# A change to a kernel

A Trainium2 kernel in raw Bass. Each change is traced through the code before it is run; then its result is given, and at the end why.

## The inputs

From the reference program:

~~~python
kernel_name = 'mk_gnn_preln_d2_gnn_r64_2385e5'
~~~

The reference program's inputs, by name, type and shape:

~~~text
x: float32 [50000, 96]
src: int32 [12500]
dst: int32 [12500]
edge_attr_96: float32 [12500, 96]
L0_gnn_W_self: float32 [96, 96]
L0_gnn_W_neigh: float32 [96, 96]
L0_gnn_b: float32 [96]
L1_gnn_W_edge: float32 [96, 96]
L1_gnn_b_edge: float32 [96]
L1_gnn_eps: float32 []
L1_gnn_W1: float32 [96, 96]
L1_gnn_b1: float32 [96]
L1_gnn_W2: float32 [96, 96]
L1_gnn_b2: float32 [96]
~~~

## The kernel

This version passes the check below. Parts that the changes do not touch are left out, as marked.

~~~python
from collections import Counter
from contextlib import ExitStack, contextmanager
import numpy as np
import concourse.bass as bass
from concourse import mybir
N_NODES = 50000
N_EDGES = 12500
H = 96
LN_EPS = 1e-5
P = 128
LAST_ACT = range(5)
RING = 4
ACT_TILES = ((), (), (0, 1), (2, 3), (4, 5), (6, 7))
OWN_TILES = (8, 9)
HALF = 5
UNIT = 2 * HALF
COLS = HALF * P
K1 = H + 1
PAIRS = -(-N_NODES // (UNIT * P))
ROWS = N_NODES // (P * UNIT) * UNIT
SLOTS = -(-N_EDGES // (UNIT * P)) * UNIT * P
ETILES = SLOTS // P
EUNITS = ETILES // UNIT
CHUNKS = 2 * EUNITS
FULL_ROWS = N_EDGES // P
REST = N_EDGES - FULL_ROWS * P
MAP_ROWS = 80
BIG = 1 << 17
f32, bf16, i32 = mybir.dt.float32, mybir.dt.bfloat16, mybir.dt.int32
ALU = mybir.AluOpType
ACT = mybir.ActivationFunctionType
class Tally:
    def __init__(self):
        self.base, self.now, self.per, self.i = Counter(), Counter(), {}, None
    def at(self, name, k=1):
        fixed = self.base[name] + self.now[name] + k
        if self.i is None or not self.per.get(name):
            return fixed
        return self.i * self.per[name] + fixed
    def take(self, name, n=1):
        value = self.at(name)
        self.now[name] += n
        return value
    @contextmanager
    def loop(self, engine, times, per):
        self.base.update(self.now)
        self.now.clear()
        with engine.Fori(0, times) as i:
            self.i, self.per = i, per
            yield i
            for name, n in self.now.items():
                assert n == per.get(name, 0), (name, n, per.get(name))
        self.i, self.per = None, {}
        self.now.clear()
        for name, n in per.items():
            self.base[name] += n * times
LN_TICKS = 12
RSQRT_MAGIC = float(0x5F1FFFF9 - (1 << 22) - (1 << 30))
RSQRT_K, RSQRT_C = 0.703952253, 0.703952253 * 2.38924456
N1_LAST = 2 * PAIRS
F2_LAST = 2 * PAIRS
SIDES = 2 * EUNITS
def build(nc, x, src, dst, edge_attr, w_self, w_neigh, b_self, w_edge, b_edge, eps, w1, b1, w2, b2, out):
    slot_of_node = nc.dram_tensor("slot_of_node", (N_NODES, 1), i32, kind="Internal").ap()
    x_slots = nc.dram_tensor("x_slots", (2 * EUNITS, P, UNIT * H), f32, kind="Internal").ap()
    table = [nc.dram_tensor(f"neigh_table{l}", (SLOTS, H), f32, kind="Internal").ap() for l in range(3)]
    edge_rows = nc.dram_tensor("edge_rows", (SLOTS, H), f32, kind="Internal").ap()
    cont_rows = nc.dram_tensor("cont_rows", (SLOTS,), bf16, kind="Internal").ap()
    with ExitStack() as ctx:
        def sb(name, shape, dt=f32):
            return ctx.enter_context(nc.sbuf_tensor(name, shape, dt))
        def sem(name):
            return ctx.enter_context(nc.semaphore(name))
        ident = sb("ident", [P, P])
        w_raw = sb("w_raw", [H, 5, H])
        WS = sb("WS", [K1, K1])
        WN = sb("WN", [K1, K1])
        WE = sb("WE", [K1, H])
        W1 = sb("W1", [K1, H])
        W1S = sb("W1S", [K1, H])
        W2 = sb("W2", [K1, H])
# ... lines 82 to 93 left out
        R = sb("R", [P, RING, UNIT, H])
        z1 = sb("z1", [P, UNIT, K1])
        z2 = sb("z2", [P, UNIT, K1])
# ... lines 97 to 100 left out
        gb = sb("gb", [K1, COLS])
        state = sb("state", [K1, 2 * SLOTS])
        same = sb("same", [K1, SLOTS], bf16)
        xg = sb("xg", [P, 2, UNIT, H])
        G = sb("G", [P, 2, HALF, H])
        T = sb("T", [P, 2, HALF, H])
        S = sb("S", [K1, 2, COLS])
# ... lines 108 to 115 left out
        F = {f"F{k}": ctx.enter_context(nc.psum_tensor(f"F{k}", [P, 1024], f32)) for k in range(3)}
        Nb = {f"N{k}": ctx.enter_context(nc.psum_tensor(f"N{k}", [P, 512], f32)) for k in range(2)}
        full = {k: sem(f"{k}_full") for k in (*F, *Nb)}
        done = {k: sem(f"{k}_done") for k in (*F, *Nb)}
        z_full = {k: sem(f"{k}_full") for k in ("z1", "z2")}
        z2_act = sem("z2_act")
        shift_ready = sem("shift_ready")
        ln_tick = sem("ln_tick")
        x_in = [sem(f"x_in{b}") for b in range(RING)]
# ... lines 125 to 136 left out
        scanned = sem("scanned")
        deg_done = sem("deg_done")
        t_full = sem("t_full")
        t_out = [sem(f"t_out{u}") for u in range(2)]
# ... lines 141 to 160 left out
        def node_rows(t, pair):
            own = t[0:P * ROWS, :].rearrange("(p r) f -> p r f", p=P)
            return own[:, bass.ds(pair * UNIT, UNIT), :]
        def last_rows(t):
            return t[N_NODES - P * UNIT:N_NODES, :].rearrange("(p r) f -> p r f", p=P)
        def slot_rows(t, chunk):
            return t[bass.ds(chunk * COLS, COLS), :].rearrange("(t p) f -> p t f", p=P)
        block = ctx.enter_context(nc.Block())
        @block.sync
        def _(sp):
# ... lines 171 to 183 left out
            for q in range(1, RING):
                sp.dma_start(R[:, q], node_rows(x, q)).then_inc(x_in[q], 16)
            sp.wait_ge(consts_dve, 3)
            for m, b in ((WS, b_self), (WE, b_edge), (W1, b1), (W1S, b1), (W2, b2)):
# ... lines 188 to 198 left out
            sp.dma_start(same[:, 1:SLOTS], cont_rows[0:SLOTS - 1].rearrange("(a e) -> a e", a=1)
                         .broadcast_to([K1, SLOTS - 1])).then_inc(same_ready, 16)
            def nodes(i, k, load=True, sage=True, last=False, slots=False):
                if load:
                    sp.wait_ge(y_out[k], 16 * (i + 1))
                    rows = last_rows(x) if last else node_rows(x, 4 * i + 4 + k)
                    sp.dma_start(R[:, k], rows).then_inc(x_in[k], 16)
                t.take("N1", int(sage))
                sp.wait_ge(done["N1"], t.take("N1") + 1)
                b = (k + 1) % RING
                if last and not load:
                    for j in range(RING):
                        sp.wait_ge(y_out[j], 16 * (PAIRS // RING - (j == b)))
                rows = last_rows(out) if last and not load else node_rows(out, 4 * i + 1 + k)
                sp.dma_start(rows, R[:, b]).then_inc(y_out[b], 16)
                if slots:
                    u = k % 2
                    sp.wait_ge(xg_in[u], 16 * UNIT * (2 * i + k // 2 + 1))
                    sp.dma_start(x_slots[bass.ds(4 * i + k, 1), :, :].rearrange("a p c -> (a p) c"),
                                 xg[:, u].rearrange("p t f -> p (t f)")).then_inc(xg_out[u], 16)
            t.take("N1")
            nodes(-1, 3, load=False)
            TURNS = PAIRS // RING - 1
            with t.loop(sp, SIDES // RING, {"N1": 8}) as i:
                for k in range(RING):
                    nodes(i, k, slots=True)
            with t.loop(sp, TURNS - 1 - SIDES // RING, {"N1": 8}) as i:
                for k in range(RING):
                    nodes(i + SIDES // RING, k)
            for k in range(RING):
                nodes(TURNS - 1, k, last=k == RING - 1)
            nodes(TURNS, 0, load=False)
            nodes(TURNS, 1, load=False)
            nodes(TURNS, 2, load=False, sage=False, last=True)
            for l in range(3):
                with t.loop(sp, EUNITS, {"T": 2}) as i:
                    for u in range(2):
                        sp.wait_ge(t_full, t.take("T"))
                        sp.dma_start(slot_rows(table[l], 2 * i + u), T[:, u]).then_inc(t_out[u], 16)
            sp.wait_ge(t_out[0], 16 * 3 * EUNITS)
            sp.wait_ge(t_out[1], 16 * 3 * EUNITS)
            sp.wait_ge(xg_out[0], 16 * EUNITS)
            sp.wait_ge(xg_out[1], 16 * EUNITS)
            sp.wait_ge(edges_copied, 32)
            def last_loads(turn, u, n1=None):
                if n1 is not None:
                    sp.wait_ge(done["N1"], n1)
                for k, j in ((0, turn), (1, turn + EUNITS)):
                    sp.dma_start(xg[:, u, k * HALF:(k + 1) * HALF, :].rearrange("p t f -> p (t f)"),
                                 x_slots[bass.ds(j, 1), :, u * HALF * H:(u + 1) * HALF * H]
                                 .rearrange("a p c -> (a p) c")).then_inc(e_in[u], 16)
                sp.dma_start(T[:, u], slot_rows(table[2], 2 * turn + u)).then_inc(e_in[u], 16)
                if n1 is not None:
                    sp.wait_ge(full["F2"], F2_LAST + 1 + 2 * (2 * turn + u - 2))
                sp.dma_start(er[:, u], slot_rows(edge_rows, 2 * turn + u)).then_inc(e_in[u], 16)
            last_loads(0, 0)
            last_loads(0, 1)
# ... lines 256 to 263 left out
        def _(pool):
# ... lines 265 to 272 left out
            pool.wait_ge(consts_pool, 4)
            def order():
                pool.sem_inc(pool_order, 1)
            def copy_indices(to, of):
                pool.tensor_copy(to, of).then_inc(idx_copied, 1)
                pool.wait_ge(idx_copied, t.take("copy"))
                order()
            def map_unit(unit, u, first):
                if not first:
                    pool.wait_ge(map_in[u], 16 * UNIT * t.at("map", 0))
# ... lines 283 to 289 left out
            def map_lookup(unit, u):
                copy_indices(iring[:, u], x_idx[:, bass.ds(unit * UNIT, UNIT)])
                for k in range(UNIT):
                    pool.indirect_dma_start(
                        out=qring[:, u, k:k + 1], out_offset=None, in_=slot_of_node,
                        in_offset=bass.IndirectOffsetOnAxis(ap=iring[:, u, k:k + 1], axis=0),
                        bounds_check=N_NODES - 1, oob_is_err=False).then_inc(q_in[u], 16)
# ... lines 297 to 337 left out
            def neighbours(l, c, u, use):
                pool.wait_ge(g_zero[u], use)
                order()
                copy_indices(iring[:, u, 0:HALF], q_idx[:, bass.ds(c * HALF, HALF)])
                for k in range(HALF):
                    pool.indirect_dma_start(
                        out=G[:, u, k, :], out_offset=None, in_=table[l],
                        in_offset=bass.IndirectOffsetOnAxis(ap=iring[:, u, k:k + 1], axis=0),
                        bounds_check=SLOTS - 1, oob_is_err=False).then_inc(g_in[u], 16)
# ... lines 347 to 372 left out
            def gather(c, use):
                neighbours(2, c, use[1], 2 * EUNITS + use[0] + 1)
# ... lines 375 to 388 left out
        def _(pe):
            t = Tally()
            def claim(name):
                pe.wait_ge(done[name], t.at(name))
            def fill(name, last):
                last.then_inc(full[name], 1)
                t.take(name)
            def transposes(name, z):
                for k in range(HALF):
                    last = nc.tensor.transpose(F[name][0:z.shape[2], k * P:(k + 1) * P], z[:, k, :], ident[:])
                fill(name, last)
            def wide(name, w, h, rows, more=()):
                for lo, n in ((0, 512), (512, COLS - 512)):
                    tiles = [k for k in range(HALF) if lo <= k * P < lo + n] if more else []
                    last = nc.tensor.matmul(F[name][0:rows, lo:lo + n], w, h[:, lo:lo + n] if not callable(h)
                                            else h(lo, n), start=True, stop=True)
                    for k in tiles:
                        last = nc.tensor.matmul(F[name][0:H, k * P:(k + 1) * P], more[k], ident[:],
                                                start=False, stop=True, skip_group_check=True)
                fill(name, last)
            def tall(name, h, w, width, rows=None):
                if rows is not None:
                    nc.tensor.matmul(Nb[name][:, 0:HALF * width], ident[:], rows.rearrange("p t f -> p (t f)"),
                                     start=True, stop=True)
                for k in range(HALF):
                    last = nc.tensor.matmul(Nb[name][:, k * width:(k + 1) * width], h[:, k * P:(k + 1) * P], w,
                                            start=rows is None, stop=True, skip_group_check=rows is not None)
                fill(name, last)
            pe.wait_ge(consts_pool, 3)
            pe.wait_ge(loaded_w, 16 * 5)
            claim("F0")
            for n in range(5):
                last = nc.tensor.transpose(F["F0"][0:H, n * H:(n + 1) * H], w_raw[:, n, :],
                                           ident[0:H, 0:H])
            fill("F0", last)
            pe.wait_ge(rows_ready, 1)
            claim("N0")
            for k in range(3):
                last = nc.tensor.transpose(Nb["N0"][:, k * ETILES:(k + 1) * ETILES], rows_f[:, k, :],
                                           ident[0:ETILES, 0:ETILES])
            fill("N0", last)
            pe.wait_ge(weights_sb, 1)
            pe.wait_ge(loaded_b, 16 * 6)
            pe.wait_ge(consts_dve, 3)
            def nodes(first, second, slots=False):
                if first:
                    pe.wait_ge(z_full["z1"], t.take("z1"))
                    claim("F0")
                    transposes("F0", z1[:, 0:HALF, :])
                    claim("F1")
                    transposes("F1", z1[:, HALF:UNIT, :])
                    for _ in range(2):
                        claim("F0")
                        wide("F0", WS[:], ha, K1)
                        claim("F1")
                        wide("F1", WS[:], hb, K1)
                    claim("F0")
                    claim("N0")
                    tall("N0", ha, WS[:, 0:H], H)
                if second:
                    pe.wait_ge(z2_act, t.at("z2"))
                    pe.wait_ge(z_full["z2"], t.at("z2"))
                    t.take("z2")
                    claim("F2")
                    transposes("F2", z2[:, 0:HALF, :])
                claim("F1")
                if first:
                    claim("N1")
                    tall("N1", hb, WS[:, 0:H], H)
                if second:
                    transposes("F1", z2[:, HALF:UNIT, :])
                    claim("F2")
                    wide("F2", W1S[:], ga, H)
                    if slots:
                        pe.wait_ge(zg_full, t.take("zg"))
                        transposes("F0", zx[:, 0:HALF, :])
                    claim("F1")
                    wide("F1", W1S[:], gb, H)
                    claim("F2")
                    claim("N0")
                    tall("N0", ga, W2[:], H)
                    if slots:
                        claim("F0")
                        transposes("F0", zx[:, HALF:UNIT, :])
                    claim("F1")
                    claim("N1")
                    tall("N1", gb, W2[:], H)
            nodes(True, False)
            nodes(True, True)
            nodes(True, True)
            per = {"F0": 6, "F1": 10, "F2": 4, "N0": 4, "N1": 4, "z1": 2, "z2": 2}
            with t.loop(pe, SIDES // 2, {**per, "F0": 10, "zg": 2}):
                nodes(True, True, slots=True)
                nodes(True, True, slots=True)
            with t.loop(pe, (PAIRS - SIDES - 4) // 2, per):
                nodes(True, True)
                nodes(True, True)
            nodes(True, True)
            nodes(False, True)
            def columns(side, c):
                return lambda lo, n: state[:, bass.ds(side * SLOTS + c * COLS + lo, n)]
            def layer_step(l, turn, u, a, b, f):
                c = 2 * turn + u
                if a and l:
                    pe.wait_ge(g_in[u], 16 * HALF * (EUNITS * (l - 1) + turn + 1))
                    claim("F0")
                    wide("F0", WS[:], columns(0, c), K1, [G[:, u, k, :] for k in range(HALF)])
                if b:
                    pe.wait_ge(scanned, t.take("scan"))
                    claim("N0")
                    tall("N0", S[:, 1 - u], WN[:], K1)
                if f:
                    t_use = t.take("T")
                    if l < 2:
                        pe.wait_ge(t_full, t_use)
                        claim("F1")
                        wide("F1", WS[:], columns(1, c - 2), K1, [T[:, u, k, :] for k in range(HALF)])
            pe.wait_ge(done["F0"], t.at("F0", 0) + 1)
            for l in range(3):
                layer_step(l, 0, 0, True, False, False)
                layer_step(l, 0, 1, True, True, False)
                with t.loop(pe, EUNITS - 1, {"F0": 2 * (l > 0), "N0": 2, "F1": 2 * (l < 2), "scan": 2,
                                             "T": 2}) as i:
                    for u in range(2):
                        layer_step(l, i + 1, u, True, True, True)
                layer_step(l, EUNITS, 0, False, True, True)
                layer_step(l, EUNITS, 1, False, False, True)
            def last_step(turn, k, a, b, c):
                u, q, use = k % 2, 4 * turn + k, 2 * turn + k // 2
                if a:
                    pe.wait_ge(state_copied, t.take("hc"))
                    pe.wait_ge(g_in[u], 16 * HALF * (2 * EUNITS + use + 1))
                    claim("N0")
                    tall("N0", ha, WS[:, 0:H], H, G[:, u])
                    pe.wait_ge(e_in[u], 16 * 4 * (use + 1))
                    claim("N1")
                    tall("N1", hb, WS[:, 0:H], H, T[:, u])
                if c:
                    pe.wait_ge(h_mixed, t.take("mix"))
                    claim("F1")
                    wide("F1", W1[:], columns(1, q - 2), H)
                if b:
                    pe.wait_ge(z2_act, t.take("z2"))
                    pe.wait_ge(z_full["z2"], t.at("z2", 0))
                    claim("F0")
                    transposes("F0", z2[:, 0:HALF, :])
                    claim("F1")
                    transposes("F1", z2[:, HALF:UNIT, :])
                    claim("F2")
                    pe.wait_ge(done["F0"], t.at("F0"))
                    h = columns(0, q - 1)
                    for lo, n in ((0, 512), (512, COLS - 512)):
                        nc.tensor.matmul(F["F2"][0:H, lo:lo + n], WE[:], ga[:, lo:lo + n], start=True, stop=False)
                        last = nc.tensor.matmul(F["F2"][0:H, lo:lo + n], ident[0:K1, 0:H], h(lo, n),
                                                start=False, stop=True)
                    fill("F2", last)
                if c:
                    if not b:
                        claim("F1")
                    claim("N1")
                    tall("N1", gb, W2[:], H)
                if a:
                    claim("F2")
                    transposes("F2", er[:, u])
            for k in range(RING):
                last_step(0, k, True, k > 0, k > 1)
            with t.loop(pe, CHUNKS // RING - 1, {"F0": 4, "F1": 8, "F2": 8, "N0": 4, "N1": 8, "z2": 4, "hc": 4,
# ... lines 556 to 561 left out
        def _(act):
            t = Tally()
            for name in F:
                act.sem_inc(done[name], 1)
            def drain(name, to, rows, relu=True, order=False):
                act.wait_ge(full[name], t.take(name))
                if order:
                    act.sem_inc(act_order, 1)
                nc.scalar.activation(to, F[name][0:rows, 0:COLS], ACT.Relu if relu else ACT.Copy)\
                    .then_inc(done[name], 1)
            act.wait_ge(full["F0"], t.take("F0"))
            act.wait_ge(consts_dve, 3)
            for n, (m, w) in enumerate(((WS, 0), (WN, 1), (WE, 2), (W1, 3), (W2, 4))):
                last = nc.scalar.activation(m[0:H, 0:H], F["F0"][0:H, w * H:(w + 1) * H], ACT.Copy)
            last = nc.scalar.activation(W1S[0:H, :], F["F0"][0:H, 3 * H:4 * H], ACT.Copy)
            last.then_inc(done["F0"], 1)
            def normalise(rows, tiles):
                for k in tiles:
                    last = nc.scalar.activation(z2[:, k, 0:H], rows[:, k, :], ACT.Identity,
                                                bias=shift[:, k:k + 1], scale=rstd[:, k:k + 1])
                return last
            def nodes(b, first, second, slots=None):
                for n, tiles in enumerate(ACT_TILES):
                    if first:
                        name, to = (("F0", ha), ("F1", hb))[n % 2]
                        drain(name, to[:], K1)
                    if second and tiles:
                        if not any(ACT_TILES[:n]):
                            act.wait_ge(shift_ready, t.take("shift"))
                        last = normalise(R[:, b], tiles)
                        if not any(ACT_TILES[n + 1:]):
                            last.then_inc(z2_act, 1)
                if second:
                    drain("F2", ga[:], K1)
                    drain("F1", gb[:], K1)
                    drain("F2", ga[0:H, :], H)
                    if slots is not None:
                        drain("F0", state[:, bass.ds(slots * 2 * COLS, COLS)], K1, order=True)
                    drain("F1", gb[0:H, :], H)
                    if slots is not None:
                        drain("F0", state[:, bass.ds(slots * 2 * COLS + COLS, COLS)], K1, order=True)
            nodes(3, True, False)
            nodes(0, True, True)
            nodes(1, True, True)
            per = {"F0": 3 * RING, "F1": 5 * RING, "F2": 2 * RING, "shift": RING}
            with t.loop(act, SIDES // RING, {**per, "F0": 5 * RING}) as i:
                for k in range(RING):
                    nodes((2 + k) % RING, True, True, slots=4 * i + k)
            with t.loop(act, (PAIRS - SIDES - 4) // RING, per):
                for k in range(RING):
                    nodes((2 + k) % RING, True, True)
            nodes(2, True, True)
            nodes(3, False, True)
            def layer_step(l, c, a, f):
                if a and l:
                    drain("F0", state[:, bass.ds(c * COLS, COLS)], K1, order=True)
                if f and l < 2:
                    drain("F1", state[:, bass.ds(SLOTS + (c - 2) * COLS, COLS)], K1, order=True)
            for l in range(3):
                layer_step(l, 0, True, False)
                layer_step(l, 1, True, False)
                with t.loop(act, EUNITS - 1, {"F0": 2 * (l > 0), "F1": 2 * (l < 2)}) as i:
                    for u in range(2):
                        layer_step(l, 2 * i + 2 + u, True, True)
                layer_step(l, CHUNKS, False, True)
                layer_step(l, CHUNKS + 1, False, True)
            act.wait_ge(done["F0"], t.at("F0", 0) + 1)
            act.wait_ge(done["F1"], t.at("F1", 0) + 1)
            def copy_states(q):
                nc.scalar.activation(ha[:], state[:, bass.ds(q * COLS, COLS)], ACT.Copy)
                nc.scalar.activation(hb[:], state[:, bass.ds(SLOTS + q * COLS, COLS)], ACT.Copy)\
                    .then_inc(state_copied, 1)
            def last_step(turn, k, a, b, c, more=True):
                q = 4 * turn + k
                if c:
                    drain("F1", gb[0:H, :], H)
                if b:
                    drain("F0", state[:, bass.ds((q - 1) * COLS, COLS)], K1, order=True)
                    drain("F1", state[:, bass.ds(SLOTS + (q - 1) * COLS, COLS)], K1, order=True)
                    drain("F2", state[0:H, bass.ds((q - 1) * COLS, COLS)], H, order=True)
                if a:
                    act.wait_ge(full["N1"], t.take("N1", 1 + c))
                    act.sem_inc(act_order, 1)
                    if more:
                        copy_states(q + 1)
                    act.wait_ge(shift_ready, t.take("shift"))
                    normalise(R[:, k], LAST_ACT).then_inc(z2_act, 1)
                    drain("F2", ga[0:H, :], H, relu=False)
            copy_states(0)
            t.base["N1"] = N1_LAST
            for k in range(RING):
                last_step(0, k, True, k > 0, k > 1)
# ... lines 654 to 661 left out
        def _(dve):
# ... lines 663 to 704 left out
            dve.sem_inc(done["N0"], 1)
            def tick(last):
                last.then_inc(ln_tick, 1)
                dve.wait_ge(ln_tick, t.take("ln"))
            def statistics(rows, col):
                for k in range(UNIT):
                    last = nc.vector.bn_stats(st[:, col + k, :], rows[:, k, :])
                return last
            def moments(c):
                nc.vector.tensor_tensor(mean[:, c], st[:, c, 1], st[:, c, 4], ALU.add)
                nc.vector.tensor_tensor(diff[:, c], st[:, c, 1], st[:, c, 4], ALU.subtract)
                tick(nc.vector.scalar_tensor_tensor(out=var[:, c], in0=st[:, c, 2], scalar=H * LN_EPS,
                                                    in1=st[:, c, 5], op0=ALU.add, op1=ALU.add))
                nc.vector.tensor_scalar(mean[:, c], mean[:, c], 0.5, None, ALU.mult)
                tick(nc.vector.scalar_tensor_tensor(out=diff[:, c], in0=diff[:, c], scalar=-0.125, in1=diff[:, c],
                                                    op0=ALU.mult, op1=ALU.mult))
                tick(nc.vector.scalar_tensor_tensor(out=var[:, c], in0=var[:, c], scalar=-0.5 / H,
                                                    in1=diff[:, c], op0=ALU.mult, op1=ALU.add))
                tick(nc.vector.tensor_scalar(rstd[:, c].bitcast(i32), var[:, c].bitcast(i32), -0.5, RSQRT_MAGIC,
                                             ALU.mult, ALU.add))
                tick(nc.vector.scalar_tensor_tensor(out=diff[:, c], in0=var[:, c], scalar=3.0 * RSQRT_K,
                                                    in1=rstd[:, c], op0=ALU.mult, op1=ALU.mult))
                tick(nc.vector.tensor_tensor(diff[:, c], diff[:, c], rstd[:, c], ALU.mult))
                tick(nc.vector.scalar_tensor_tensor(out=rstd[:, c], in0=diff[:, c], scalar=1.5 * RSQRT_C,
                                                    in1=rstd[:, c], op0=ALU.add, op1=ALU.mult))
                tick(nc.vector.scalar_tensor_tensor(out=diff[:, c], in0=var[:, c], scalar=1.0 / 2.25,
                                                    in1=rstd[:, c], op0=ALU.mult, op1=ALU.mult))
                tick(nc.vector.tensor_tensor(diff[:, c], diff[:, c], rstd[:, c], ALU.mult))
                tick(nc.vector.scalar_tensor_tensor(out=diff[:, c], in0=diff[:, c], scalar=5.0 / 3.0,
                                                    in1=diff[:, c], op0=ALU.add, op1=ALU.mult))
                tick(nc.vector.scalar_tensor_tensor(out=rstd[:, c], in0=diff[:, c], scalar=1.25,
                                                    in1=rstd[:, c], op0=ALU.add, op1=ALU.mult))
            def normalise(rows, z, col, tiles=range(UNIT)):
                for k in tiles:
                    last = nc.vector.tensor_scalar(z[:, k, 0:H], rows[:, k, :], mean[:, col + k:col + k + 1],
                                                   rstd[:, col + k:col + k + 1], ALU.subtract, ALU.mult)
                return last
            def layernorm(rows, z):
                tick(statistics(rows, UNIT))
                moments(slice(UNIT, 2 * UNIT))
                return normalise(rows, z, UNIT)
            def add_rows(name, to, rows):
                dve.wait_ge(full[name], t.take(name))
                nc.vector.tensor_tensor(to, rows, Nb[name][:, 0:HALF * H].rearrange("p (t f) -> p t f", f=H),
                                        ALU.add).then_inc(done[name], 1)
            lo, hi = slice(0, HALF), slice(HALF, UNIT)
            def nodes(i, k, first=True, second=True, ahead=True, slots=False, slots_before=True):
                t.take("F1", 3 * first + 2 * second)
                t.take("F0", 3 * first + 2 * (slots and slots_before))
                mine, before = R[:, (k + 2) % RING], R[:, (k + 1) % RING]
                if first:
                    add_rows("N0", mine[:, lo], mine[:, lo])
                    add_rows("N1", mine[:, hi], mine[:, hi])
                    dve.wait_ge(done["N1"], t.at("N1", 0) + 1)
                    last = statistics(mine, 0)
                    if ahead:
                        dve.wait_ge(x_in[k], 16 * (i + 2))
                        last = statistics(R[:, k], UNIT)
                    if slots:
                        dve.wait_ge(xg_in[k % 2], 16 * UNIT * (2 * i + k // 2 + 1))
                        last = statistics(xg[:, k % 2], 2 * UNIT)
                    tick(last)
                    if second:
                        dve.wait_ge(z2_act, t.take("z2_act"))
                    moments(slice(0, (1 + ahead + slots) * UNIT))
                    nc.vector.scalar_tensor_tensor(out=shift[:], in0=mean[:, 0:UNIT], scalar=-1.0,
                                                   in1=rstd[:, 0:UNIT], op0=ALU.mult, op1=ALU.mult)\
                        .then_inc(shift_ready, 1)
                if second:
                    add_rows("N0", before[:, lo], before[:, lo])
                    add_rows("N1", before[:, hi], before[:, hi])
                if first:
                    if second:
                        dve.wait_ge(full["F1"], t.at("F1", -1))
                    normalise(mine, z2, 0, OWN_TILES).then_inc(z_full["z2"], 1)
                if ahead:
                    dve.wait_ge(full["F1"], t.at("F1"))
                    normalise(R[:, k], z1, UNIT).then_inc(z_full["z1"], 1)
                if slots:
                    if slots_before:
                        dve.wait_ge(full["F0"], t.at("F0", 0))
                    normalise(xg[:, k % 2], zx, 2 * UNIT).then_inc(zg_full, 1)
            t.take("F0")
            for q in range(2):
                dve.wait_ge(x_in[q], 16)
                if q:
                    dve.wait_ge(full["F1"], t.at("F1"))
                layernorm(R[:, q], z1).then_inc(z_full["z1"], 1)
            nodes(-1, 2, second=False)
            nodes(-1, 3)
            turns, with_slots = PAIRS // RING - 1, SIDES // RING
            for k in range(RING):
                nodes(0, k, slots=True, slots_before=k > 0)
            per = {"F1": 5 * RING, "F0": 3 * RING, "N0": 2 * RING, "N1": 2 * RING, "ln": RING * LN_TICKS,
                   "z2_act": RING}
            with t.loop(dve, with_slots - 1, {**per, "F0": 5 * RING}) as i:
                for k in range(RING):
                    nodes(i + 1, k, slots=True)
            t.take("F0", 2)
            with t.loop(dve, turns - with_slots, per) as i:
                for k in range(RING):
                    nodes(i + with_slots, k)
            nodes(turns, 0, ahead=False)
            nodes(turns, 1, ahead=False)
            nodes(turns, 2, first=False, ahead=False)
            t.take("F2", 2 * PAIRS)
            def scan(c, u, data):
                if not (isinstance(c, int) and c == 0):
                    dve.wait_ge(scanned, t.at("scan", 0))
                nc.vector.tensor_tensor_scan(S[:, u], same[:, bass.ds(c * COLS, COLS)], data,
                                             S[:, 1 - u, COLS - 1:COLS], ALU.mult, ALU.add)\
                    .then_inc(scanned, 1)
                t.take("scan")
            dve.wait_ge(same_ready, 16)
            dve.wait_ge(done["F0"], t.at("F0", 0) + 1)
            def layer_step(l, turn, u, a, b, f, reused=True):
                c = 2 * turn + u
                if a:
                    if l:
                        dve.wait_ge(full["F0"], t.at("F0"))
                        nc.vector.memset(G[:, u], 0.0).then_inc(g_zero[u], 1)
                        dve.wait_ge(done["F0"], t.take("F0") + 1)
                    scan(c, u, state[:, bass.ds(c * COLS, COLS)])
                if b:
                    dve.wait_ge(full["N0"], t.take("N0"))
                    sums = Nb["N0"][:, 0:HALF * K1].rearrange("p (t f) -> p t f", f=K1)
                    degrees = rdeg[:, bass.ds((c - 1) * HALF, HALF)]
                    if l == 0:
                        nc.vector.reciprocal(degrees, sums[:, :, H]).then_inc(deg_done, 1)
                        dve.wait_ge(deg_done, t.take("deg"))
                    if reused:
                        dve.wait_ge(t_out[1 - u], 16 * (l * EUNITS + turn - 1 + u))
                        dve.wait_ge(full["F1"], t.at("F1", 0))
                    nc.vector.tensor_tensor(T[:, 1 - u], sums[:, :, 0:H],
                                            degrees.unsqueeze(2).broadcast_to([P, HALF, H]),
                                            ALU.mult).then_inc(t_full, 1)
                    dve.wait_ge(t_full, t.take("T"))
                    dve.sem_inc(done["N0"], 1)
                if f:
                    t.take("F1", int(l < 2))
            for l in range(3):
                layer_step(l, 0, 0, True, False, False)
                layer_step(l, 0, 1, True, True, False, reused=l > 0)
                start = 1
                if l == 0:
                    layer_step(l, 1, 0, True, True, True, reused=False)
                    layer_step(l, 1, 1, True, True, True)
                    start = 2
                with t.loop(dve, EUNITS - start, {"scan": 2, "N0": 2, "T": 2, "deg": 2 * (l == 0),
                                                  "F1": 2 * (l < 2), "F0": 2 * (l > 0)}) as i:
                    for u in range(2):
                        layer_step(l, i + start, u, True, True, True)
                layer_step(l, EUNITS, 0, False, True, True)
                layer_step(l, EUNITS, 1, False, False, True)
            for b in range(RING):
                dve.wait_ge(y_out[b], 16 * (PAIRS // RING))
            def last_step(turn, k, a, b, c, reused=True):
                u, q, use = k % 2, 4 * turn + k, 2 * turn + k // 2
                if a:
                    dve.wait_ge(e_in[u], 16 * 4 * (use + 1))
                    if reused:
                        dve.wait_ge(yo[u], 16 * HALF * (use - 1))
                    add_rows("N0", R[:, k, lo], xg[:, u, lo])
                    add_rows("N1", R[:, k, hi], xg[:, u, hi])
                    nc.vector.memset(G[:, u], 0.0).then_inc(g_zero[u], 1)
                    dve.wait_ge(done["N1"], t.at("N1", 0) + 1)
                    tick(statistics(R[:, k], 0))
                    dve.wait_ge(z2_act, t.take("z2_act"))
                    moments(slice(0, UNIT))
                    nc.vector.scalar_tensor_tensor(out=shift[:], in0=mean[:, 0:UNIT], scalar=-1.0,
                                                   in1=rstd[:, 0:UNIT], op0=ALU.mult, op1=ALU.mult)\
                        .then_inc(shift_ready, 1)
                if c:
                    t.take("F1")
                if b:
                    dve.wait_ge(done["F2"], t.take("F2") + 1)
                    dve.wait_ge(scanned, t.at("scan", 0))
                    nc.vector.tensor_tensor_scan(S[0:H, 1 - u], same[0:H, bass.ds((q - 1) * COLS, COLS)],
                                                 state[0:H, bass.ds((q - 1) * COLS, COLS)],
                                                 S[0:H, u, COLS - 1:COLS],
                                                 ALU.mult, ALU.add).then_inc(scanned, 1)
                    dve.wait_ge(scanned, t.take("scan"))
                    dve.wait_ge(done["F1"], t.take("F1") + 1)
                    h = state[0:H, bass.ds(SLOTS + (q - 1) * COLS, COLS)]
                    nc.vector.scalar_tensor_tensor(out=h, in0=h, scalar=eps1[0:H, :], in1=S[0:H, 1 - u],
                                                   op0=ALU.mult, op1=ALU.add).then_inc(h_mixed, 1)
                if a:
                    t.take("F2")
                    own = [k for k in range(UNIT) if k not in LAST_ACT]
                    normalise(R[:, k], z2, 0, own).then_inc(z_full["z2"], 1)
                if c:
                    r = R[:, (k - 2) % RING, hi]
                    add_rows("N1", r, r)
            for k in range(RING):
                last_step(0, k, True, k > 0, k > 1, reused=False)
            with t.loop(dve, CHUNKS // RING - 1, {"N0": 4, "N1": 8, "ln": 4 * LN_TICKS, "F2": 8, "F1": 8,
                                                  "scan": 4, "z2_act": 4}) as i:
                for k in range(RING):
                    last_step(i + 1, k, True, True, True)
            last_step(CHUNKS // RING, 0, False, True, True)
            last_step(CHUNKS // RING, 1, False, False, True)
_INS = ["x", "src", "dst", "edge_attr_96", "L0_gnn_W_self", "L0_gnn_W_neigh", "L0_gnn_b", "L1_gnn_W_edge",
        "L1_gnn_b_edge", "L1_gnn_eps", "L1_gnn_W1", "L1_gnn_b1", "L1_gnn_W2", "L1_gnn_b2"]
def kernel(**inputs):
# ... lines 909 to 912 left out
    for name in _INS:
# ... lines 914 to 917 left out
        args.append(nc.dram_tensor("in_" + name, a.shape, mybir.dt.from_np(a.dtype), kind="ExternalInput").ap())
    out = nc.dram_tensor("out", (N_NODES, H), f32, kind="ExternalOutput").ap()
# ... lines 920 to 923 left out
~~~

## The check

Each version is built for the chip and then run in the instruction-level simulator with its race detector on. The run must end, and the outputs must be finite and agree with the reference within bounds. A version can fail by a data race, a semaphore race, a deadlock, NaN or inf, wrong values, a read of memory that it has not written, or a refusal by the build. The simulator fills memory that was never written with NaN and refuses most reads of bytes that still belong to an earlier tile.

## Change 1, to the kernel above

~~~diff
--- before.py
+++ after.py
@@ -59,6 +59,7 @@
 RSQRT_K, RSQRT_C = 0.703952253, 0.703952253 * 2.38924456
 N1_LAST = 2 * PAIRS
 F2_LAST = 2 * PAIRS
+LATE = 8
 SIDES = 2 * EUNITS
 def build(nc, x, src, dst, edge_attr, w_self, w_neigh, b_self, w_edge, b_edge, eps, w1, b1, w2, b2, out):
     slot_of_node = nc.dram_tensor("slot_of_node", (N_NODES, 1), i32, kind="Internal").ap()
@@ -218,23 +219,39 @@
                                  xg[:, u].rearrange("p t f -> p (t f)")).then_inc(xg_out[u], 16)
             t.take("N1")
             nodes(-1, 3, load=False)
-            TURNS = PAIRS // RING - 1
             with t.loop(sp, SIDES // RING, {"N1": 8}) as i:
                 for k in range(RING):
                     nodes(i, k, slots=True)
-            with t.loop(sp, TURNS - 1 - SIDES // RING, {"N1": 8}) as i:
+            def step(q, **more):
+                nodes((q - 2) // RING, (q - 2) % RING, **more)
+            for q in range(SIDES + 2, PAIRS - 2 * LATE):
+                step(q)
+            def store(l, chunk, u):
+                sp.wait_ge(t_full, t.take("T"))
+                sp.dma_start(slot_rows(table[l], chunk), T[:, u]).then_inc(t_out[u], 16)
+            def turn_stores(l, turn):
+                store(l, 2 * turn - 1, 1)
+                store(l, 2 * turn, 0)
+            store(0, 0, 0)
+            with t.loop(sp, EUNITS - 1, {"T": 2}) as i:
+                turn_stores(0, i + 1)
+            store(0, CHUNKS - 1, 1)
+            store(1, 0, 0)
+            q = PAIRS - 2 * LATE
+            with t.loop(sp, LATE // RING, {"T": 2 * RING, "N1": 2 * RING}) as i:
                 for k in range(RING):
-                    nodes(i + SIDES // RING, k)
-            for k in range(RING):
-                nodes(TURNS - 1, k, last=k == RING - 1)
-            nodes(TURNS, 0, load=False)
-            nodes(TURNS, 1, load=False)
-            nodes(TURNS, 2, load=False, sage=False, last=True)
-            for l in range(3):
-                with t.loop(sp, EUNITS, {"T": 2}) as i:
-                    for u in range(2):
-                        sp.wait_ge(t_full, t.take("T"))
-                        sp.dma_start(slot_rows(table[l], 2 * i + u), T[:, u]).then_inc(t_out[u], 16)
+                    turn_stores(1, 4 * i + 1 + k)
+                    nodes(i + (q - 2 + k) // RING, (q - 2 + k) % RING)
+            turn_stores(1, EUNITS - 1)
+            store(1, CHUNKS - 1, 1)
+            store(2, 0, 0)
+            for turn in range(1, 1 + LATE):
+                turn_stores(2, turn)
+                q = PAIRS - 1 - LATE + turn
+                step(q, load=q < PAIRS - 2, last=q == PAIRS - 3)
+            turn_stores(2, EUNITS - 1)
+            store(2, CHUNKS - 1, 1)
+            step(PAIRS, load=False, sage=False, last=True)
             sp.wait_ge(t_out[0], 16 * 3 * EUNITS)
             sp.wait_ge(t_out[1], 16 * 3 * EUNITS)
             sp.wait_ge(xg_out[0], 16 * EUNITS)
@@ -445,17 +462,15 @@
                     claim("F0")
                     claim("N0")
                     tall("N0", ha, WS[:, 0:H], H)
-                if second:
-                    pe.wait_ge(z2_act, t.at("z2"))
-                    pe.wait_ge(z_full["z2"], t.at("z2"))
-                    t.take("z2")
-                    claim("F2")
-                    transposes("F2", z2[:, 0:HALF, :])
                 claim("F1")
                 if first:
                     claim("N1")
                     tall("N1", hb, WS[:, 0:H], H)
                 if second:
+                    pe.wait_ge(z2_act, t.take("z2"))
+                    pe.wait_ge(z_full["z2"], t.at("z2", 0))
+                    claim("F2")
+                    transposes("F2", z2[:, 0:HALF, :])
                     transposes("F1", z2[:, HALF:UNIT, :])
                     claim("F2")
                     wide("F2", W1S[:], ga, H)
@@ -480,11 +495,8 @@
             with t.loop(pe, SIDES // 2, {**per, "F0": 10, "zg": 2}):
                 nodes(True, True, slots=True)
                 nodes(True, True, slots=True)
-            with t.loop(pe, (PAIRS - SIDES - 4) // 2, per):
+            for q in range(SIDES + 3, PAIRS - 2 * LATE):
                 nodes(True, True)
-                nodes(True, True)
-            nodes(True, True)
-            nodes(False, True)
             def columns(side, c):
                 return lambda lo, n: state[:, bass.ds(side * SLOTS + c * COLS + lo, n)]
             def layer_step(l, turn, u, a, b, f):
@@ -507,12 +519,20 @@
             for l in range(3):
                 layer_step(l, 0, 0, True, False, False)
                 layer_step(l, 0, 1, True, True, False)
-                with t.loop(pe, EUNITS - 1, {"F0": 2 * (l > 0), "N0": 2, "F1": 2 * (l < 2), "scan": 2,
-                                             "T": 2}) as i:
+                late = LATE if l else 0
+                layer = {"F0": 2 * (l > 0), "N0": 2, "F1": 2 * (l < 2), "scan": 2, "T": 2}
+                if l:
+                    both = {name: layer.get(name, 0) + per.get(name, 0) // 2 for name in {**per, **layer}}
+                    with t.loop(pe, late, both) as i:
+                        for u in range(2):
+                            layer_step(l, i + 1, u, True, True, True)
+                        nodes(True, True)
+                with t.loop(pe, EUNITS - 1 - late, layer) as i:
                     for u in range(2):
-                        layer_step(l, i + 1, u, True, True, True)
+                        layer_step(l, i + 1 + late, u, True, True, True)
                 layer_step(l, EUNITS, 0, False, True, True)
                 layer_step(l, EUNITS, 1, False, False, True)
+            nodes(False, True)
             def last_step(turn, k, a, b, c):
                 u, q, use = k % 2, 4 * turn + k, 2 * turn + k // 2
                 if a:
@@ -534,6 +554,12 @@
                     transposes("F0", z2[:, 0:HALF, :])
                     claim("F1")
                     transposes("F1", z2[:, HALF:UNIT, :])
+                if c:
+                    if not b:
+                        claim("F1")
+                    claim("N1")
+                    tall("N1", gb, W2[:], H)
+                if b:
                     claim("F2")
                     pe.wait_ge(done["F0"], t.at("F0"))
                     h = columns(0, q - 1)
@@ -542,11 +568,6 @@
                         last = nc.tensor.matmul(F["F2"][0:H, lo:lo + n], ident[0:K1, 0:H], h(lo, n),
                                                 start=False, stop=True)
                     fill("F2", last)
-                if c:
-                    if not b:
-                        claim("F1")
-                    claim("N1")
-                    tall("N1", gb, W2[:], H)
                 if a:
                     claim("F2")
                     transposes("F2", er[:, u])
@@ -607,11 +628,8 @@
             with t.loop(act, SIDES // RING, {**per, "F0": 5 * RING}) as i:
                 for k in range(RING):
                     nodes((2 + k) % RING, True, True, slots=4 * i + k)
-            with t.loop(act, (PAIRS - SIDES - 4) // RING, per):
-                for k in range(RING):
-                    nodes((2 + k) % RING, True, True)
-            nodes(2, True, True)
-            nodes(3, False, True)
+            for q in range(SIDES + 3, PAIRS - 2 * LATE):
+                nodes((q - 1) % RING, True, True)
             def layer_step(l, c, a, f):
                 if a and l:
                     drain("F0", state[:, bass.ds(c * COLS, COLS)], K1, order=True)
@@ -620,11 +638,21 @@
             for l in range(3):
                 layer_step(l, 0, True, False)
                 layer_step(l, 1, True, False)
-                with t.loop(act, EUNITS - 1, {"F0": 2 * (l > 0), "F1": 2 * (l < 2)}) as i:
+                late = LATE if l else 0
+                layer = {"F0": 2 * (l > 0), "F1": 2 * (l < 2)}
+                if l:
+                    both = {name: RING * layer.get(name, 0) + per[name] for name in per}
+                    with t.loop(act, late // RING, both) as i:
+                        for k in range(RING):
+                            for u in range(2):
+                                layer_step(l, 8 * i + (2 + 2 * k + u), True, True)
+                            nodes((PAIRS - 2 * LATE - 1 + k) % RING, True, True)
+                with t.loop(act, EUNITS - 1 - late, layer) as i:
                     for u in range(2):
-                        layer_step(l, 2 * i + 2 + u, True, True)
+                        layer_step(l, 2 * i + (2 * late + 2 + u), True, True)
                 layer_step(l, CHUNKS, False, True)
                 layer_step(l, CHUNKS + 1, False, True)
+            nodes((PAIRS - 1) % RING, False, True)
             act.wait_ge(done["F0"], t.at("F0", 0) + 1)
             act.wait_ge(done["F1"], t.at("F1", 0) + 1)
             def copy_states(q):
@@ -638,12 +666,14 @@
                 if b:
                     drain("F0", state[:, bass.ds((q - 1) * COLS, COLS)], K1, order=True)
                     drain("F1", state[:, bass.ds(SLOTS + (q - 1) * COLS, COLS)], K1, order=True)
-                    drain("F2", state[0:H, bass.ds((q - 1) * COLS, COLS)], H, order=True)
                 if a:
                     act.wait_ge(full["N1"], t.take("N1", 1 + c))
                     act.sem_inc(act_order, 1)
                     if more:
                         copy_states(q + 1)
+                if b:
+                    drain("F2", state[0:H, bass.ds((q - 1) * COLS, COLS)], H, order=True)
+                if a:
                     act.wait_ge(shift_ready, t.take("shift"))
                     normalise(R[:, k], LAST_ACT).then_inc(z2_act, 1)
                     drain("F2", ga[0:H, :], H, relu=False)
@@ -748,7 +778,11 @@
                 nc.vector.tensor_tensor(to, rows, Nb[name][:, 0:HALF * H].rearrange("p (t f) -> p t f", f=H),
                                         ALU.add).then_inc(done[name], 1)
             lo, hi = slice(0, HALF), slice(HALF, UNIT)
-            def nodes(i, k, first=True, second=True, ahead=True, slots=False, slots_before=True):
+            def nodes(i, k, first=True, second=True, ahead=True, slots=False, slots_before=True,
+                      after=True):
+                if after:
+                    dve.wait_ge(full["F1"], t.at("F1"))
+                    normalise(R[:, (k + 3) % RING], z1, UNIT).then_inc(z_full["z1"], 1)
                 t.take("F1", 3 * first + 2 * second)
                 t.take("F0", 3 * first + 2 * (slots and slots_before))
                 mine, before = R[:, (k + 2) % RING], R[:, (k + 1) % RING]
@@ -777,22 +811,19 @@
                     if second:
                         dve.wait_ge(full["F1"], t.at("F1", -1))
                     normalise(mine, z2, 0, OWN_TILES).then_inc(z_full["z2"], 1)
-                if ahead:
-                    dve.wait_ge(full["F1"], t.at("F1"))
-                    normalise(R[:, k], z1, UNIT).then_inc(z_full["z1"], 1)
                 if slots:
                     if slots_before:
                         dve.wait_ge(full["F0"], t.at("F0", 0))
                     normalise(xg[:, k % 2], zx, 2 * UNIT).then_inc(zg_full, 1)
             t.take("F0")
-            for q in range(2):
-                dve.wait_ge(x_in[q], 16)
-                if q:
-                    dve.wait_ge(full["F1"], t.at("F1"))
-                layernorm(R[:, q], z1).then_inc(z_full["z1"], 1)
+            dve.wait_ge(x_in[0], 16)
+            layernorm(R[:, 0], z1).then_inc(z_full["z1"], 1)
+            dve.wait_ge(x_in[1], 16)
+            tick(statistics(R[:, 1], UNIT))
+            moments(slice(UNIT, 2 * UNIT))
             nodes(-1, 2, second=False)
             nodes(-1, 3)
-            turns, with_slots = PAIRS // RING - 1, SIDES // RING
+            with_slots = SIDES // RING
             for k in range(RING):
                 nodes(0, k, slots=True, slots_before=k > 0)
             per = {"F1": 5 * RING, "F0": 3 * RING, "N0": 2 * RING, "N1": 2 * RING, "ln": RING * LN_TICKS,
@@ -801,13 +832,10 @@
                 for k in range(RING):
                     nodes(i + 1, k, slots=True)
             t.take("F0", 2)
-            with t.loop(dve, turns - with_slots, per) as i:
-                for k in range(RING):
-                    nodes(i + with_slots, k)
-            nodes(turns, 0, ahead=False)
-            nodes(turns, 1, ahead=False)
-            nodes(turns, 2, first=False, ahead=False)
-            t.take("F2", 2 * PAIRS)
+            def step(q, **more):
+                nodes((q - 2) // RING, (q - 2) % RING, **more)
+            for q in range(SIDES + 2, PAIRS - 2 * LATE):
+                step(q)
             def scan(c, u, data):
                 if not (isinstance(c, int) and c == 0):
                     dve.wait_ge(scanned, t.at("scan", 0))
@@ -850,12 +878,30 @@
                     layer_step(l, 1, 0, True, True, True, reused=False)
                     layer_step(l, 1, 1, True, True, True)
                     start = 2
-                with t.loop(dve, EUNITS - start, {"scan": 2, "N0": 2, "T": 2, "deg": 2 * (l == 0),
-                                                  "F1": 2 * (l < 2), "F0": 2 * (l > 0)}) as i:
+                layer = {"scan": 2, "N0": 2, "T": 2, "deg": 2 * (l == 0), "F1": 2 * (l < 2), "F0": 2 * (l > 0)}
+                q = PAIRS - 2 * LATE
+                if l == 1:
+                    with t.loop(dve, LATE // RING, {name: RING * layer.get(name, 0) + per.get(name, 0)
+                                                    for name in {**per, **layer}}) as i:
+                        for k in range(RING):
+                            for u in range(2):
+                                layer_step(l, 4 * i + (1 + k), u, True, True, True)
+                            nodes(i + (q - 2 + k) // RING, (q - 2 + k) % RING)
+                    start += LATE
+                if l == 2:
+                    for turn in range(1, 1 + LATE):
+                        for u in range(2):
+                            layer_step(l, turn, u, True, True, True)
+                        q = PAIRS - 1 - LATE + turn
+                        step(q, ahead=q < PAIRS - 2, after=q < PAIRS - 1)
+                    start += LATE
+                with t.loop(dve, EUNITS - start, layer) as i:
                     for u in range(2):
                         layer_step(l, i + start, u, True, True, True)
                 layer_step(l, EUNITS, 0, False, True, True)
                 layer_step(l, EUNITS, 1, False, False, True)
+            step(PAIRS, first=False, ahead=False, after=False)
+            t.take("F2", F2_LAST)
             for b in range(RING):
                 dve.wait_ge(y_out[b], 16 * (PAIRS // RING))
             def last_step(turn, k, a, b, c, reused=True):
@@ -876,6 +922,8 @@
                         .then_inc(shift_ready, 1)
                 if c:
                     t.take("F1")
+                    r = R[:, (k - 2) % RING, hi]
+                    add_rows("N1", r, r)
                 if b:
                     dve.wait_ge(done["F2"], t.take("F2") + 1)
                     dve.wait_ge(scanned, t.at("scan", 0))
@@ -892,9 +940,6 @@
                     t.take("F2")
                     own = [k for k in range(UNIT) if k not in LAST_ACT]
                     normalise(R[:, k], z2, 0, own).then_inc(z_full["z2"], 1)
-                if c:
-                    r = R[:, (k - 2) % RING, hi]
-                    add_rows("N1", r, r)
             for k in range(RING):
                 last_step(0, k, True, k > 0, k > 1, reused=False)
             with t.loop(dve, CHUNKS // RING - 1, {"N0": 4, "N1": 8, "ln": 4 * LN_TICKS, "F2": 8, "F1": 8,
~~~

### Trace

1. Hunks in order.
 - `LATE = 8` is added.
 - SP: the table stores are split into `store`/`turn_stores`. Pairs 24..39 are interleaved with layers 1 and 2 (`R`, `T`, `x_in`, `y_out`, `t_out`, `done["N1"]`).
 - PE `nodes`: `tall("N1", hb…)` moves before the z2 waits and F2 transposes.
 - PE: node calls move into layers 1 and 2, with `nodes(False, True)` after them.
 - PE `last_step`: `tall("N1", gb…)` moves before the F2 group.
 - ACT: the same interleaving. In `last_step`, `drain("F2", state…)` moves after `copy_states`.
 - DVE `nodes`: the z1 normalise moves from the end (pair q+2) to the start (pair q+1), and the prologue is reshaped.
 - DVE: interleaving, with `t.take("F2", F2_LAST)` later. In `last_step`, the `c` add moves before `b`.

2. Constants: PAIRS=40, EUNITS=10, CHUNKS=20, SIDES=20, PAIRS-2*LATE=24. Are all pairs covered once on every engine?
 - PE: q=0,1,2, then 20 in the loop (3..22), then 23. Layer 1 runs 8 trips (24..31), layer 2 runs 8 (32..39), then the tail.
 - ACT: 0,1,2, 3..22, 23, then 2 trips of 4 per layer. R index (24-1+0)%4=3 is pair 23's slot, and at q=32 31%4=3 gives the same. The tail is 39%4=3.
 - DVE: 0,1, 2..21, 22,23, then 24..31, 32..39, 40.
 - SP: 1, 2..21, 22,23, then the same.
 The coverage agrees.

3. Loop counters against `assert n == per.get(...)`.
 - PE `both`: F0 2+3, F1 2+5 (layer 1) or 0+5 (layer 2), F2 2, N0 2+2, N1 2, z1 1, z2 1, scan 2, T 2. Two layer steps and one node call use exactly these.
 - ACT: F0 8+12, F1 8+20 or 20, F2 8, shift 4.
 - DVE layer 1: F0 20, F1 28, N0 16, N1 8, ln 48 (one statistics tick plus eleven in `moments`, four times), scan 8, T 8, deg 0.
 - SP: T 8, N1 8.
 The remainder loops run 10-1-8=1 trip: PE turn 9, ACT c=18+u, DVE start=9. No assertion fires.

4. New z1 timing. Could DVE overwrite z1 before PE reads it? At the start of DVE `nodes(q)` the line is `dve.wait_ge(full["F1"], t.at("F1"))`, before the takes.
 - q=0: the value is 1, PE's F1 transpose of z1 for pair 0; the F0 transpose is earlier in PE's program order, and matmuls complete in order. R index (2+3)%4=1 is pair 1.
 - q=23: F1 taken is 3+22*5=113, so the wait is 114, the first F1 fill of PE's pair 23. DVE then writes z1 for pair 24.
 - q=24: 118 after pair 23 plus 20 from layer 0, plus layer 1's F1 fills at turn 1. PE issues them in that same order.
 - Last: `after=q < PAIRS - 1` gives writes at q=0..38, plus the first one: 40 writes for 40 PE takes.
 The wait covers the reuse.

5. Are mean/rstd for that normalise still right? Pair q+1's statistics sit in columns UNIT..2*UNIT, computed by `moments` in `nodes(q-1)`. The last write of `moments` is ticked, and `moments` of q rewrites them only afterwards. For pair 1, `tick(statistics(R[:, 1], UNIT))` and `moments` precede `nodes(-1, 2)`. The same-engine read-after-write danger the Trainium skill's Vector engine page describes is met by the tick waits.

6. z2 in PE `nodes`. `z_full["z2"]` is read by `t.at("z2", 0)` after `take`, the same value as before. F1 is claimed before the moved block, and `tall` touches only N1, so F1 is still claimed when its transposes run. `claim("N1")` needs pair q-2's second add, which DVE does in `nodes(q-1)` without needing this step. DVE's `t.at("F1", -1)` is still the fourth F1 fill, the upper z2 transposes. No cycle appears.

7. SP loads and stores in the loop. With q=24, `(22+k)//4, (22+k)%4` gives (5,2),(5,3),(6,0),(6,1). Trip 0, k=0 loads pair 4*5+4+2=26 into R[2] after y_out[2]≥96, six stores: pairs 2..22. Pair 22 is stored at step 23. At q=37, `last` loads pair 39's rows into R[3] after y_out[3]≥144, and DVE waits x_in[3]≥160, ten loads. At q=40, b=3; the other three y_out must reach 160 and its own 144 before the overlapping last store. Reuse of R is ordered.

8. Could SP and DVE wait on each other? In turn t of layer 1, DVE raises t_full for chunks 2t-1 and 2t, then enters `nodes(q)` and needs x_in for pair q+2. SP stores those two chunks, then issues that load. SP's following `done["N1"]` wait is met by the same DVE node call, and DVE's next `t_out[1-u]` wait concerns stores from the previous turn. For turn 1 of layer 1, u=0: 16*(10+0), ten stores of T[1], which ended with `store(0, CHUNKS - 1, 1)`. No circular wait shows.

9. T, G and F-bank reuse with nodes between. DVE waits `full["F1"], t.at("F1", 0)`, which now includes the five node fills of the previous turn. PE can finish these: z1 and z2 are written, the shift was raised, and ACT drains in the same order (layer F0/F1, then node). G's memset waits `full["F0"], t.at("F0")`, the layer fill itself, since DVE takes layer 1, layer 1, node 3 like PE. Nb["N0"] is shared, but every `tall` there is preceded by `claim("N0")`. Layer 2's T is not read by PE F1, matching `if l < 2`.

10. State rows. Layer 1's F0 reads columns filled by slot drains 1..20. DVE's start wait counts F0: 1+6+60+38+2+6=113 taken; PE fills 1+72+40=113. PE waits for the matching done, 114 with ACT's initial increment. So neither layer phase begins before the slots are in `state`.

11. Tail. `nodes(False, True)` on PE and ACT and `step(PAIRS, …)` on DVE follow layer 2. N1 fills are 80=N1_LAST and F2 fills 80=F2_LAST. ACT's `copy_states` overwrites ha/hb after it has waited later F2/F1 fills, so PE's reads are finished. DVE's first final `z2_act` take follows 39 takes and waits for 40, raised by ACT's tail.

12. `last_step` order. Does DVE now stall at the `c` add? PE's `tall("N1", gb…)` needs h_mixed for q-2 (DVE step q-1), z2 of q-1 (previous step), the F1 drain into gb (ACT's first drain of the step) and the first N1 add (DVE `a`, already issued). It therefore fills. For the last step, `if not b: claim("F1")` protects gb. N1 order is a then c on PE and DVE, and ACT's `t.take("N1", 1 + c)` returns the first of the pair.

13. ACT `copy_states(q + 1)` before the F2 drain writes chunk copies of q+1, while F2 drains into q-1: disjoint. PE F2 needs done F0 of the same step, drained before the copy. DVE's `done["F2"]` needs that drain, and ACT reaches it after the first N1 fill. The moved add on R[(k-2)%4, hi] touches rows whose z2 reads ended two steps ago.

14. Pool's waits (map_unit, rows_unit, scatter) are partly left out; whether Pool awaits y_out before the layer gathers cannot be seen. Its visible `g_zero` and `idx_copied` waits keep their values. `done["N1"]` totals are also unchanged in the final stage. DVE still waits every y_out for 160 before `last_step`.

15. Weighing: no printed line gives a race, a miscount or a cycle. The riskiest new access is DVE's early write of z1 for pair q+1, closed by `dve.wait_ge(full["F1"], t.at("F1"))`. The remaining doubt is a hidden Pool wait that would now close a cycle. The forecast is that the version passes.

Verdict before the run: it passes the check (chance of passing: 84 in 100).

### Result

The version passed the check.

## Why change 1 passed

A near version failed with a data race:

~~~text
RaceCondition: Single-core race (core 0)
READ(state) without proper synchronization with prior op WRITE(state) which is Activation instruction #857, but this READ is only synchronized with Activation instructions through #855.
Prior Instruction I-5103 : ACT Activation out=[dt.float32@state_set:[[25600, 97], [1, 640]]] in=[dt.float32@F0_set:[[1024, 97], [1, 640]], 0, 1, 0] func=ActivationFunctionType.Relu  update:S[F0_done]++1
[cut]
~~~

From that version to this one:

~~~diff
--- before.py
+++ after.py
@@ -902,4 +902,5 @@
                 layer_step(l, EUNITS, 1, False, False, True)
             step(PAIRS, first=False, ahead=False, after=False)
+            t.take("F2", F2_LAST)
             for b in range(RING):
                 dve.wait_ge(y_out[b], 16 * (PAIRS // RING))
~~~

The change moves the pair work into layers 1 and 2, and DVE's bookkeeping take of F2, which must still come before `last_step`, moves with the tail: `step(PAIRS, first=False, ahead=False, after=False)` is now followed by `t.take("F2", F2_LAST)`. DVE's `nodes` never takes F2, yet PE fills it twice in each of 40 pairs, 80 in all, and ACT starts `done["F2"]` at 1.

In `last_step`, k=0 takes one more. At k=1, `dve.wait_ge(done["F2"], t.take("F2") + 1)` therefore asks for 80+2+1=83, which is the drain of PE's 82nd fill. ACT issues the F0, F1 and F2 state drains in that order, and the F2 wait is the only printed DVE wait in that `b` block that covers the F0 drain before the scan reads `state`.

The near version lacks exactly the take. Its wait asks for 3, long since met. The message names an ACT Relu from `F0_set` into 97 partitions of `state`, unsynchronized with a later read; the reader is likely the DVE scan of `state[0:H, ...]`. The rule, from the code, is that on a semaphore that is only ever raised, a wait that is to prove an increment must count every earlier increment of that semaphore. The message shows the order lost without it.

On a chip. No chip run of this version is shown, and a pass in the simulator leaves that open.

The trace in hindsight. The forecast was right. Step 11 came nearest: it recounts 80 F2 fills as `F2_LAST`, but it does not carry the offset to DVE's `done["F2"]` wait (83 at k=1) or to the scan. Step 13 says that wait "needs that drain" without computing its value. Step 15 names the early z1 write as the riskiest access; its wait does hold (114 at q=23), but the near run shows the F2 offset as a break point. Step 14 rested on left-out Pool lines; the result settles, for the simulator, its doubt about a cycle through a hidden Pool wait.

To carry over. When work that fills a semaphore moves past other phases, recompute the absolute value of the first later wait on every engine, including an engine that only skips those counts with a bulk `take`.
